# Four-stage attention decoder over 16 batches with context cross-attention

A Trainium2 kernel in Tile, and a series of changes to it. Each change is traced through the code, then its result is given.

The kernel keeps the activations of 16 batches in four resident tiles `xs[g]` and updates them in place through layers of self-attention, cross-attention and feed-forward blocks, followed by a gated scan and a last attention over the context. TensorE does the matmuls, many of them on operands split into a high and a low part, ScalarE the activation functions, and VectorE and GpSimd most of the splits, sums and reductions. Python generators in `Flow` hold projections, epilogues and key/value loads, and the main loops step them between score tiles, so the order of steps is the order of the emitted code. Tiles come from pools with few slots per tag, and the framework derives semaphores and slot waits from the accesses.

## The inputs

The reference program's inputs, by name, type and shape:

~~~text
x: float32 [16, 100, 256]
ctx_1024: float32 [16, 361, 256]
L0_xattn_sa_q_W: float32 [256, 256]
L0_xattn_sa_q_b: float32 [256]
L0_xattn_sa_k_W: float32 [256, 256]
L0_xattn_sa_k_b: float32 [256]
L0_xattn_sa_v_W: float32 [256, 256]
L0_xattn_sa_v_b: float32 [256]
L0_xattn_ca_q_W: float32 [256, 256]
L0_xattn_ca_q_b: float32 [256]
L0_xattn_ca_k_W: float32 [256, 256]
L0_xattn_ca_k_b: float32 [256]
L0_xattn_ca_v_W: float32 [256, 256]
L0_xattn_ca_v_b: float32 [256]
L0_xattn_m_Wq: float32 [16, 16, 256]
L0_xattn_m_bq: float32 [16, 16]
L0_xattn_m_Wk: float32 [16, 16, 256]
L0_xattn_m_bk: float32 [16, 16]
L0_xattn_m_Wv: float32 [16, 16, 256]
L0_xattn_m_bv: float32 [16, 16]
L0_xattn_m_Wo: float32 [256, 256]
L0_xattn_m_bo: float32 [256]
L0_xattn_c_Wq: float32 [16, 16, 256]
L0_xattn_c_bq: float32 [16, 16]
L0_xattn_c_Wk: float32 [16, 16, 256]
L0_xattn_c_bk: float32 [16, 16]
L0_xattn_c_Wv: float32 [16, 16, 256]
L0_xattn_c_bv: float32 [16, 16]
L0_xattn_c_Wo: float32 [256, 256]
L0_xattn_c_bo: float32 [256]
L0_xattn_ff_W1: float32 [1024, 256]
L0_xattn_ff_b1: float32 [1024]
L0_xattn_ff_W2: float32 [256, 1024]
L0_xattn_ff_b2: float32 [256]
L0_xattn_ln1_g: float32 [256]
L0_xattn_ln1_b: float32 [256]
L0_xattn_ln2_g: float32 [256]
L0_xattn_ln2_b: float32 [256]
L0_xattn_ln3_g: float32 [256]
L0_xattn_ln3_b: float32 [256]
L1_xattn_sa_wq: float32 [256, 256]
L1_xattn_sa_wk: float32 [256, 256]
L1_xattn_sa_wv: float32 [256, 256]
L1_xattn_sa_wo: float32 [256, 256]
L1_xattn_samlp_wg: float32 [256, 1024]
L1_xattn_samlp_wu: float32 [256, 1024]
L1_xattn_samlp_wd: float32 [1024, 256]
L1_xattn_ca_wq: float32 [256, 256]
L1_xattn_ca_wk: float32 [256, 256]
L1_xattn_ca_wv: float32 [256, 256]
L1_xattn_ca_wo: float32 [256, 256]
L1_xattn_camlp_wg: float32 [256, 1024]
L1_xattn_camlp_wu: float32 [256, 1024]
L1_xattn_camlp_wd: float32 [1024, 256]
L2_xattn_norm1_scale: float32 [256]
L2_xattn_norm2_scale: float32 [256]
L2_xattn_Wq: float32 [256, 256]
L2_xattn_bq: float32 [256]
L2_xattn_Wk: float32 [256, 256]
L2_xattn_bk: float32 [256]
L2_xattn_Wv: float32 [256, 256]
L2_xattn_bv: float32 [256]
L2_xattn_Wz: float32 [256, 256]
L2_xattn_bz: float32 [256]
L2_xattn_Wgz: float32 [256, 256]
L2_xattn_bgz: float32 [256]
L2_xattn_Wgh: float32 [256, 256]
L2_xattn_bgh: float32 [256]
L2_xattn_Wg1: float32 [256, 64]
L2_xattn_bg1: float32 [64]
L2_xattn_Wg2: float32 [64, 256]
L2_xattn_bg2: float32 [256]
L2_xattn_Wgc1: float32 [256, 64]
L2_xattn_bgc1: float32 [64]
L2_xattn_Wgc2: float32 [64, 256]
L2_xattn_bgc2: float32 [256]
L2_xattn_Awq: float32 [256, 256]
L2_xattn_abq: float32 [256]
L2_xattn_Awk: float32 [256, 256]
L2_xattn_abk: float32 [256]
L2_xattn_Awv: float32 [256, 256]
L2_xattn_abv: float32 [256]
L2_xattn_Awo: float32 [256, 256]
L2_xattn_abo: float32 [256]
L2_xattn_Wf1: float32 [256, 1024]
L2_xattn_bf1: float32 [1024]
L2_xattn_Wf2: float32 [1024, 256]
L2_xattn_bf2: float32 [256]
L3_xattn_trans_W: float32 [512, 256]
L3_xattn_trans_b: float32 [256]
~~~

## The kernel

This version passes the check below. Parts that the changes do not touch are left out, as marked.

~~~python
import math
from contextlib import ExitStack
import concourse.bass as bass
import concourse.tile as tile
from concourse import mybir
from concourse.masks import make_identity
from concourse._compat import with_exitstack
F32 = mybir.dt.float32
F32R = mybir.dt.float32r
BF16 = mybir.dt.bfloat16
AF = mybir.ActivationFunctionType
ALU = mybir.AluOpType
AX = mybir.AxisListType
PSUM = bass.MemoryType.PSUM
DRAM = bass.MemoryType.DRAM
P = 128
NB, S, T, D = 16, 100, 361, 256
TC, NTC = 121, 3
TP = TC * NTC
TE = T + 1
TX = 364
FF = 1024
NG, GB = 4, 4
GT = GB * S
HT = GT // 2
NEG = -1.0e30
VECS = [
# ... lines 28 to 34 left out
VCOL, NVEC = {}, 0
# ... lines 36 to 39 left out
def tile_chain(ctx: ExitStack, tc: tile.TileContext, a: dict, out: bass.AP):
    nc = tc.nc
    const = ctx.enter_context(tc.tile_pool(name="const", bufs=1))
    small = ctx.enter_context(tc.tile_pool(name="small", bufs=4))
    dram = ctx.enter_context(tc.tile_pool(name="dram", bufs=2, space=DRAM))
    stage = ctx.enter_context(tc.tile_pool(name="stage", bufs=3))
    pairs = ctx.enter_context(tc.tile_pool(name="pairs", bufs=4))
    tmp = ctx.enter_context(tc.tile_pool(name="tmp", bufs=3))
    att = ctx.enter_context(tc.tile_pool(name="att", bufs=2))
    with tc.tile_pool(name="warm", bufs=1, space=PSUM) as wps, tc.tile_pool(name="warm_s", bufs=1) as wsb:
        one = wsb.tile([P, 512], BF16, name="one")
        nc.vector.memset(one, 1.0)
        junk = wps.tile([P, 512], F32, name="junk")
        for _ in range(20):
            nc.tensor.matmul(junk, lhsT=one[:, :P], rhs=one, start=True, stop=True)
    vec = const.tile([P, NVEC], F32, name="vec")
    nc.sync.dma_start(vec, a["vecs"])
    def vcol(name, c, rows=P):
        k = VCOL[name] + c
        return vec[:rows, k : k + 1]
    def vspan(name, n, rows=P):
        k = VCOL[name]
        return vec[:rows, k : k + n]
    xT = a["xT"].rearrange("(c p) t -> p c t", p=P)
    xs = []
    for g in range(NG):
        xs.append(const.tile([P, 2, GT], F32, name=f"x{g}"))
    def load_x(g):
        nc.sync.dma_start(xs[g], xT[:, :, g * GT : (g + 1) * GT])
    ident = const.tile([P, P], F32, name="ident")
    make_identity(nc, ident)
    identr = const.tile([S, S], F32R, name="identr")
    nc.gpsimd.tensor_copy(identr, ident[:S, :S])
    ones = const.tile([P, P], F32, name="ones")
    nc.gpsimd.memset(ones, 1.0 / D)
    eps5 = const.tile([P, 1], F32, name="eps5")
    nc.gpsimd.memset(eps5, 1e-5)
    eps6 = const.tile([P, 1], F32, name="eps6")
    nc.gpsimd.memset(eps6, 1e-6)
    zero = tmp.tile([S, 4, S], F32, tag="t3", name="zero")
    nc.gpsimd.memset(zero, 0.0)
    mask = const.tile([S, 4, S], F32R, name="mask")
    nc.gpsimd.affine_select(
        out=zero, in_=zero, compare_op=ALU.is_ge, fill=NEG, base=0, pattern=[[0, 4], [-1, S]], channel_multiplier=1
    )
    nc.gpsimd.tensor_copy(mask, zero)
    pexp = [const.tile([S, 4 * S], F32, name=f"P{i}") for i in range(6)]
    vals = []
    for i in range(2):
        t = const.tile([TC, NTC, 512], F32, name=f"va{i}")
        nc.gpsimd.memset(t, 0.0)
        vals.append(t)
    vals4 = [t[:, :, i * D : (i + 1) * D] for t in vals for i in range(2)]
    turns = {}
    def turn(key, of):
        turns[key] = turns.get(key, -1) + 1
        return of[turns[key] % len(of)]
    def wide(v):
        return bass.AP(tensor=v.tensor, offset=v.offset, ap=[list(v.ap[0]), [64, 8], [48, 2], [1, 16]])
    class Flow:
        def __init__(self):
            self.q, self.got, self.each = [], {}, None
        def put(self, key, gen):
            self.q.append((key, gen))
        def front(self, key, gen):
            self.q.insert(0, (key, gen))
        def step(self):
            key, gen = self.q[0]
            try:
                next(gen)
            except StopIteration as r:
                self.q.pop(0)
                self.got[key] = r.value
        def tick(self):
            if self.each:
                self.each()
            if self.q:
                self.step()
        def need(self, key):
            while key not in self.got:
                self.step()
            return self.got.pop(key)
        def drain(self):
            while self.q:
                self.step()
    flow = Flow()
    table = ["ln"]
    nc.scalar.preload_act_table_set("natural_log_exp_and_others")
    NPT = 7
    def clear_pads():
        for t in pexp:
            nc.gpsimd.memset(t[:, T:TP], 0.0)
    def mm(dst, ps):
        n = len(ps)
        for i, (l, r) in enumerate(ps):
            nc.tensor.matmul(dst, lhsT=l, rhs=r, start=i == 0, stop=i == n - 1)
    def mm3(dst, ps, first=True, last=True):
        ms = []
        for (lh, ll), (rh, rl) in ps:
            ms += [(lh, rh), (lh, rl), (ll, rh)]
        n = len(ms)
        for i, (l, r) in enumerate(ms):
            nc.tensor.matmul(dst, lhsT=l, rhs=r, start=first and i == 0, stop=last and i == n - 1)
    def part(t, *i):
        return t[:, 0][(slice(None),) + i], t[:, 1][(slice(None),) + i]
    def split(hi, lo, src, fast=False):
        nc.vector.tensor_copy(hi, src)
        if fast:
            nc.vector.tensor_tensor(lo, src, hi, ALU.subtract)
        else:
            nc.gpsimd.tensor_tensor(lo, src, hi, ALU.subtract)
    def split_ps(hi, lo, src, bias=None, scale=None):
        if bias is not None:
            nc.scalar.activation(hi, src, AF.Identity, bias=bias)
            nc.vector.scalar_tensor_tensor(lo, src, bias, hi, ALU.add, ALU.subtract)
        else:
            s = 1.0 if scale is None else scale
            nc.scalar.activation(hi, src, AF.Copy, scale=s)
            nc.vector.scalar_tensor_tensor(lo, src, s, hi, ALU.mult, ALU.subtract)
    def pair(tag="xp", pool=None, name="xp"):
        return (pool or pairs).tile([P, 2, 2, GT], F32R, tag=tag, name=name)
    def split_x(x, fast=True):
        t = pair()
        for c in range(2):
            split(t[:, 0, c, :], t[:, 1, c, :], x[:, c, :], fast or c == 0)
        return t
    def gcols(t):
        return lambda k: part(t, k, slice(None))
    flip = [0]
    def unit_tile(wp):
        return wp.tile([P, 2, 2, D], F32R, tag="w", name="w")
    def load_raw(view):
        raw = stage.tile([P, 2, D], F32, tag="raw", name="raw")
        nc.sync.dma_start(raw, view.rearrange("(c p) n -> p c n", p=P))
        return raw
    def unit(wp, view, scale=None, t=None):
        raw = load_raw(view)
        t = unit_tile(wp) if t is None else t
        flip[0] ^= 1
        s = 1.0 if scale is None else scale
        if flip[0]:
            nc.scalar.activation(t[:, 0], raw, AF.Copy, scale=s)
        elif scale is None:
            nc.vector.tensor_copy(t[:, 0], raw)
        else:
            nc.vector.tensor_scalar(t[:, 0], raw, s, None, ALU.mult)
        if scale is None:
            nc.gpsimd.tensor_tensor(t[:, 1], raw, t[:, 0], ALU.subtract)
        else:
            nc.vector.scalar_tensor_tensor(t[:, 1], raw, s, t[:, 0], ALU.mult, ALU.subtract)
        return t
    def units_up(wp, name):
        return [unit(wp, a[name][:, j * D : (j + 1) * D]) for j in range(FF // D)]
    def units_down(wp, name, scale=None):
        return [unit(wp, a[name][j * D : (j + 1) * D, :], scale) for j in range(FF // D)]
    def wcols(w, k, c):
        return part(w, k, slice(c * P, (c + 1) * P))
    def fuse(ps, t, left, right, n=D, at=0, scale=None):
        for ci in range(2):
            b = ps.tile([P, 512], F32, tag="mm", name="fuse_ps")
            mm(b[:, :n], [(left[:, k, ci * P : (ci + 1) * P], right[:, k, :n]) for k in range(2)])
            split_ps(t[:, 0, ci, at : at + n], t[:, 1, ci, at : at + n], b[:, :n], scale=scale)
    def fuse_bias(ps, dst, w, v, add, chunks, rows=P, at=0):
        b = ps.tile([P, 512], F32, tag="mm", name="fuseb_ps")
        for c in range(chunks):
            mm(b[at : at + rows, c : c + 1], [(w[:, k, c * P : c * P + rows], v(k)) for k in range(2)])
        nc.vector.tensor_tensor(dst[at : at + rows, :chunks], b[at : at + rows, :chunks], add, ALU.add)
    def linear(ps, w, x, to, tag="mm"):
        for c in range(2):
            b = ps.tile([P, 512], F32, tag=tag, name="lin_ps")
            mm3(b[:, :GT], [(wcols(w, k, c), x(k)) for k in range(2)])
            to(c, b[:, :GT])
            yield
    def out_residual(ps, w, o, x, bias):
        def to(c, b):
            if bias is None:
                nc.vector.tensor_tensor(x[:, c, :], b, x[:, c, :], ALU.add)
            else:
                nc.vector.scalar_tensor_tensor(x[:, c, :], b, bias(c), x[:, c, :], ALU.add, ALU.add)
        yield from linear(ps, w, gcols(o), to)
    def run(gen):
        for _ in gen:
            pass
    def rstd_of(ps, src, eps):
        sq = tmp.tile([P, 2, GT], F32, tag="t3", name="sq")
        for c in range(2):
            nc.gpsimd.tensor_tensor(sq[:, c, :], src[:, c, :], src[:, c, :], ALU.mult)
        nc.gpsimd.tensor_tensor(sq[:, 0, :], sq[:, 0, :], sq[:, 1, :], ALU.add)
        yield
        yield
        yield
        v = ps.tile([P, 512], F32, tag="mm", name="var_ps")
        mm(v[:, :GT], [(ones, sq[:, 0, :])])
        r = tmp.tile([P, GT], F32, tag="t1", name="rstd")
        if table[0] != "ln":
            nc.scalar.preload_act_table_set("natural_log_exp_and_others")
            table[0] = "ln"
        nc.scalar.activation(r, v[:, :GT], AF.Ln, bias=eps)
        nc.scalar.activation(r, r, AF.Exp, scale=-0.5)
        yield
        return r
    def layernorm(ps, x, gname, bname):
        s = tmp.tile([P, GT], F32, tag="t1", name="lnsum")
        nc.gpsimd.tensor_tensor(s, x[:, 0, :], x[:, 1, :], ALU.add)
        yield
        yield
        m = ps.tile([P, 512], F32, tag="mm", name="mean_ps")
        mm(m[:, :GT], [(ones, s)])
        xc = tmp.tile([P, 2, GT], F32, tag="t3", name="xc")
        for c in range(2):
            nc.vector.tensor_tensor(xc[:, c, :], x[:, c, :], m[:, :GT], ALU.subtract)
        rstd = yield from rstd_of(ps, xc, eps5)
        for c in range(2):
            nc.vector.scalar_tensor_tensor(xc[:, c, :], xc[:, c, :], vcol(gname, c), rstd, ALU.mult, ALU.mult)
            nc.gpsimd.tensor_scalar(x[:, c, :], xc[:, c, :], vcol(bname, c), None, ALU.add)
            yield
    def rmsnorm(ps, x, sname):
        rstd = yield from rstd_of(ps, x, eps6)
        n = tmp.tile([P, 2, GT], F32, tag="t3", name="rmsn")
        t = pair()
        for c in range(2):
            nc.vector.scalar_tensor_tensor(n[:, c, :], x[:, c, :], vcol(sname, c), rstd, ALU.mult, ALU.mult)
            split(t[:, 0, c, :], t[:, 1, c, :], n[:, c, :], fast=c == 0)
        yield
        return t
    def load_stack(t, dr, at, n, order, e):
        if e == 16:
            v = dr.rearrange("l (c h e) t -> l h e c t", h=2, e=16)
            for hh in range(2):
                for s, l in enumerate(order):
                    r = 64 * hh + 16 * s
                    nc.sync.dma_start(t[r : r + 16, :, :n].bitcast(F32), v[l, hh][:, :, at : at + n])
        else:
            v = dr.rearrange("l (h e) t -> l e h t", e=32)
            for s, l in enumerate(order):
                nc.sync.dma_start(t[32 * s : 32 * s + 32, :, :n].bitcast(F32), v[l][:, :, at : at + n])
    QO, KO = (0, 1, 0, 1), (0, 0, 1, 1)
    def to_dram(src, n, tag):
        dr = dram.tile([2, D, n], F32, tag=tag, name=tag)
        nc.sync.dma_start(dr.rearrange("l (c p) t -> p l c t", p=P), src[:, :, :, :n].bitcast(F32))
        return dr
    def project(ps, w, x, bias=None, tag="kc"):
        t = pair(tag, att, tag)
        yield from linear(
            ps, w, x, lambda c, b: split_ps(t[:, 0, c, :], t[:, 1, c, :], b, None if bias is None else bias(c))
        )
        return t
    def recips(ps, sums, nh):
        e = D // nh
        rs = small.tile([S, nh, 1], F32, tag="rs", name="rs")
        nc.vector.reciprocal(rs[:, :, 0], sums[:, :nh])
        rx = att.tile([S, nh, e], F32, tag="rx", name="rx")
# ... lines 292 to 295 left out
        tp = ps.tile([P, 512], F32, tag="tp", name="rT_ps")
        for c in range(2):
            nc.tensor.transpose(tp[:, c * S : (c + 1) * S], rf[:, c * P : (c + 1) * P], ident[:S, :S])
        rT = att.tile([P, 2 * S], F32, tag="rT", name="rT")
        nc.scalar.copy(rT, tp[:, : 2 * S])
        return rT
    def normalise(o, rT, oP, bl):
        of = att.tile([P, 2, S], F32, tag="of", name="of")
        nc.vector.tensor_tensor(
            of, o[:, : 2 * S].rearrange("p (c s) -> p c s", c=2), rT.rearrange("p (c s) -> p c s", c=2), ALU.mult
        )
        sl = slice(bl * S, (bl + 1) * S)
        split(oP[:, 0, :, sl], oP[:, 1, :, sl], of)
    def head_units(nh):
        if nh == 16:
            return [[8 * c + i + 2 * j for j in range(4)] for c in range(2) for i in range(2)]
        return [list(range(4 * u, 4 * u + 4)) for u in range(nh // 4)]
    def place(h, nh):
        if nh == 16:
            c, i, j = h // 8, h % 2, (h % 8) // 2
            return c, slice(32 * j, 32 * j + 32), slice(32 * h, 32 * h + 32), i == 0, i == 1
        e = D // nh
        c, j = h * e // P, (h * e) % P
        return c, slice(j, j + e), slice(h * e, (h + 1) * e), True, True
    def values(o, hs, nh, va, rows, pT, n):
        if nh == 4 and len(hs) == 4:
            for u in range(2):
                values(o, hs[2 * u : 2 * u + 2], nh, va, rows, lambda k, i: pT(k, 2 * u + i), n)
            return
        for k in range(n):
            for i, h in enumerate(hs):
                c, r, cols, new, end = place(h, nh)
                nc.tensor.matmul(
                    o[r, c * S : (c + 1) * S], lhsT=va[:rows, k, cols], rhs=pT(k, i),
                    start=new and k == 0, stop=end and k == n - 1,
                )
    def evac(dst, src, act):
        if act:
            nc.scalar.copy(dst, src)
        else:
            nc.vector.tensor_copy(dst, src)
    def cross_phase(ps, nh, pro, load_kv, score, epi, act_of, after=None):
# ... lines 338 to 344 left out
        def later(n, f):
            todo.setdefault(now[0] + n, []).append(f)
        def transposes(b, u, i, pt):
            tp = ps.tile([P, 512], F32, tag="tp", name="pT_ps")
            for c in range(NTC):
                nc.tensor.transpose(tp[:TC, c * S : (c + 1) * S], pt[:, c * TC : (c + 1) * TC], ident[:S, :S])
            pT = att.tile([P, 4 * S], F32, tag="pT", name="pT", bufs=NPT)
            evac(pT[:TC, : NTC * S], tp[:TC, : NTC * S], turn("ev", act_of))
            state[b, u][i] = pT
            if i == 3:
                later(2, lambda: weigh(b, u))
        def weigh(b, u):
            if u == 0:
                outs[b] = ps.tile([P, 512], F32, tag="o", name="o_ps")
            pTs = state.pop((b, u))
            values(outs[b], units[u], nh, kv[b][1], TC, lambda k, i: pTs[i][:TC, k * S : (k + 1) * S], NTC)
            if u == nh // 4 - 1:
                g, bl = b // GB, b % GB
                normalise(outs.pop(b), rT.pop(b), q[g, "o"], bl)
                kv.pop(b)
                if bl == GB - 1:
                    flow.put(("e", g), epi(g, q[g, "o"]))
        def reciprocals(b, sums):
            def run():
                rT[b] = yield from recips(ps, sums, nh)
            gen = run()
            def step():
                if next(gen, gen) is not gen:
                    later(1, step)
            step()
        todo, now = {}, [0]
        lag = 3
        for n in range(len(seq) + 16):
            now[0] = n
            if n < len(seq):
                b, u, i = seq[n]
                g, bl = b // GB, b % GB
                if u == 0 and i == 0:
                    if bl == 0:
                        q[g] = flow.need(("q", g))
                        q[g, "o"] = pair(name="oP")
                        if g + 1 < NG:
                            flow.put(("q", g + 1), pro(g + 1))
                        elif after is not None:
                            flow.put(*after)
                    kv[b] = flow.need(("kv", b))
                    sums = small.tile([S, 16], F32, tag="sums", name="sums")
                if (u, i) == ((2, 2) if nh == 16 else (0, 0)) and b + 1 < NB:
                    flow.front(("kv", b + 1), load_kv(b + 1))
                if i == 0:
                    state[b, u] = {}
                h = units[u][i]
                sc = ps.tile([P, 512], F32, tag="sc", name="sc")
                score(q[g], bl, kv[b][0], h, sc)
                nm = small.tile([S, 1], F32, tag="nm1", name="nm1", bufs=6)
                nc.vector.tensor_reduce(nm, sc[:S, :T], AX.X, ALU.max, negate=True)
                pt = turn("P", pexp)
                nc.scalar.activation(pt[:, :T], sc[:S, :T], AF.Exp, bias=nm, accum_out=sums[:, h : h + 1])
                later(lag, lambda b=b, u=u, i=i, pt=pt: transposes(b, u, i, pt))
                if u == nh // 4 - 1 and i == 3:
                    later(1, lambda b=b, sums=sums: reciprocals(b, sums))
            for f in todo.pop(n, []):
# ... lines 407 to 409 left out
    def split_context():
        for b in range(NB):
            raw = tmp.tile([P, 2, TX], F32, tag="t3", name="craw")
            nc.sync.dma_start(
                raw, a["ctxT"].rearrange("(c p) t -> p c t", p=P)[:, :, b * TX : (b + 1) * TX]
            )
            cx = att.tile([P, 2, 2, TX], F32R, tag="cx", name="cx")
            nc.vector.tensor_copy(cx[:, 0], raw)
            nc.gpsimd.tensor_tensor(cx[:, 1], raw, cx[:, 0], ALU.subtract)
            cparts.append(to_dram(cx, TX, f"cx{b}"))
            yield
    def load_context(b):
        cx = att.tile([P, 2, 2, TX], F32R, tag="cx", name="cx")
        nc.sync.dma_start(
            cx.bitcast(F32), cparts[b].rearrange("l (c p) t -> p l c t", p=P)
        )
        return cx
    def context_k(ps, cx, wk, bias):
        t = pair("kc", att, "kc")
        for c in range(2):
            q = ps.tile([P, 512], F32, tag="mm", name="k_ps")
            mm3(q[:, :TE], [(wcols(wk, k, c), part(cx, k, slice(0, TE))) for k in range(2)])
            split_ps(t[:, 0, c, :TE], t[:, 1, c, :TE], q[:, :TE], None if bias is None else bias(c))
        return t
    def context_v(ps, cx, wv, nh):
        va = turn("va", vals) if nh == 16 else turn("va4", vals4)
        for c in range(NTC):
            q = ps.tile([P, 512], F32, tag=("sc", "mm", "mm")[c], name="v_ps")
            sl = slice(c * TC, (c + 1) * TC)
            mm3(q[:TC, :D], [(part(cx, k, sl), part(wv, k, slice(0, D))) for k in range(2)])
            if nh == 16:
                evac(wide(va[:, c, :]), q[:TC, :D].rearrange("p (a i e) -> p a i e", i=2, e=16), c != 0)
            else:
                evac(va[:, c, :D], q[:TC, :D], c != 0)
        return va
    def stacked_q(qdr, e):
        qs = []
        for h in range(2):
            t = att.tile([P, 8, HT], F32R, tag="sq", name="sq")
            load_stack(t, qdr, h * HT, HT, QO, e)
            qs.append(t)
        return qs
    def stacked_kv(ps, b, wk, wv, kbias, nh):
        e = D // nh
        cx = load_context(b)
        yield
        k = context_k(ps, cx, wk, kbias)
        kdr = to_dram(k, TE, "kdr")
        ks = att.tile([P, 8, TE], F32R, tag="ks", name="ks")
        load_stack(ks, kdr, 0, TE, KO, e)
        va = context_v(ps, cx, wv, nh)
        return ks, va
    def stacked_score(e):
        def score(qs, bl, ks, h, sc):
            j, r = (h // 2, slice(64 * (h % 2), 64 * (h % 2) + 64)) if e == 16 else (h, slice(0, P))
            at = (bl % 2) * S
            nc.tensor.matmul(
                sc[:S, :TE], lhsT=qs[bl // 2][r, j, at : at + S], rhs=ks[r, j, :TE], start=True, stop=True
            )
        return score
    def wide_kv(ps, b, wk, wv):
        cx = load_context(b)
        yield
        k = context_k(ps, cx, wk, None)
        va = context_v(ps, cx, wv, 4)
        return k, va
    def wide_score(q, bl, k, h, sc):
        r, c = slice(64 * (h % 2), 64 * (h % 2) + 64), h // 2
        sl = slice(bl * S, (bl + 1) * S)
        mm3(sc[:S, :TE], [((q[r, 0, c, sl], q[r, 1, c, sl]), (k[r, 0, c, :TE], k[r, 1, c, :TE]))])
    def self_phase(ps, nh, pro, w, score, epi, causal, beside=None):
# ... lines 481 to 485 left out
        def later(n, f):
            todo.setdefault(now[0] + n, []).append(f)
        def transposes(b, u, pt):
            hs = units[u]
            n = len(hs)
            tp = ps.tile([P, 512], F32, tag="tp", name="pT_ps")
            for i in range(n):
                nc.tensor.transpose(tp[:S, i * S : (i + 1) * S], pt[:, i * S : (i + 1) * S], ident[:S, :S])
            pT = att.tile([P, 4 * S], F32, tag="pT", name="pT", bufs=NPT)
# ... lines 495 to 499 left out
        def weigh(b, u):
            if b not in outs:
                outs[b] = ps.tile([P, 512], F32, tag="o", name="o_ps")
            hs = units[u] if nh == 16 else list(range(4))
            values(outs[b], hs, nh, va[b], S, lambda k_, i: piece.pop((b, hs[i])), 1)
            if u == nu - 1:
                g, bl = b // GB, b % GB
                normalise(outs.pop(b), rT.pop(b), q[g, "o"], bl)
                va.pop(b)
                if bl == GB - 1:
                    flow.put(("e", g), epi(g, q[g, "o"]))
        def reciprocals(b, sums):
            gen = recips(ps, sums, nh)
            next(gen)
            def end():
                try:
                    while True:
                        next(gen)
                except StopIteration as r:
                    rT[b] = r.value
            later(1, end)
        def self_v(b, X):
            bl = b % GB
            sl = slice(bl * S, (bl + 1) * S)
            v = va[b] = turn("va", vals)
            p = ps.tile([P, 512], F32, tag="mm", name="v_ps")
            mm3(p[:S, :D], [(part(X, k, sl), part(w["v"], k, slice(0, D))) for k in range(2)])
            if nh == 16:
                evac(wide(v[:S, 0, :]), p[:S, :D].rearrange("p (a i e) -> p a i e", i=2, e=16), True)
            else:
                evac(v[:S, 0, :D], p[:S, :D], True)
        if not causal:
            flow.put(("q", 0), pro(0))
        for n in range(len(seq) + 6):
            now[0] = n
            if n < len(seq):
# ... lines 536 to 539 left out
                if u == 0:
# ... lines 541 to 548 left out
                    sums = small.tile([S, 16], F32, tag="sums", name="sums")
                sc = ps.tile([P, 512], F32, tag="sc", name="sc")
# ... lines 551 to 556 left out
                nm = small.tile([S, 4], F32, tag="nm", name="nm")
# ... lines 558 to 581 left out
    def hidden_split(hp, kk, h):
        split(hp[:, 0, kk, :], hp[:, 1, kk, :], h, fast=kk == 0)
    def ff_phase(ps, pro, up, w2, b2, after=None, tail=None):
        nj = FF // D
        flow.put(("x", 0), pro(0))
        for g in range(NG):
            X = flow.need(("x", g))
            x = xs[g]
            if g + 1 < NG:
                flow.put(("x", g + 1), pro(g + 1))
            elif after is not None:
                flow.put(*after)
            acc = [ps.tile([P, 512], F32, tag="mm", name="down_ps") for _ in range(2)]
            def down(j, hp):
                for c in range(2):
                    mm3(
                        acc[c][:, :GT], [(wcols(w2[j], kk, c), part(hp, kk, slice(None))) for kk in range(2)],
                        first=j == 0, last=j == nj - 1,
                    )
            before = None
            for j in range(nj):
                hp = pair(name="hp")
                for kk in range(2):
                    h = tmp.tile([P, GT], F32, tag="t1", name="hid")
                    up(X, j, kk, h)
                    hidden_split(hp, kk, h)
                    flow.tick()
                if before is not None:
                    down(*before)
                before = (j, hp)
            if g == NG - 1 and tail is not None:
                flow.put(*tail)
                flow.tick()
            down(*before)
            for c in range(2):
                if b2 is None:
                    nc.vector.tensor_tensor(x[:, c, :], acc[c][:, :GT], x[:, c, :], ALU.add)
                else:
                    nc.vector.scalar_tensor_tensor(
                        x[:, c, :], acc[c][:, :GT], vcol(b2, c), x[:, c, :], ALU.add, ALU.add
                    )
    def gelu_up(ps, func, w1, b1):
        def up(X, j, kk, h):
            b = ps.tile([P, 512], F32, tag="sc", name="up_ps")
            mm3(b[:, :GT], [(wcols(w1[j], k, kk), part(X, k, slice(None))) for k in range(2)])
            nc.scalar.activation(h, b[:, :GT], func, bias=vcol(b1, 2 * j + kk))
            table[0] = "gelu"
        return up
    def swiglu_up(ps, wg, wu):
        def up(X, j, kk, h):
            bs = []
            for w in (wg, wu):
                b = ps.tile([P, 512], F32, tag="sc", name="up_ps")
                mm3(b[:, :GT], [(wcols(w[j], k, kk), part(X, k, slice(None))) for k in range(2)])
                bs.append(b)
            nc.scalar.activation(h, bs[0][:, :GT], AF.Silu)
            table[0] = "silu"
            nc.vector.tensor_tensor(h, h, bs[1][:, :GT], ALU.mult)
        return up
    def psum_main(stack, tags):
        class Ps:
            def __init__(self):
                self.p = {t: stack.enter_context(tc.tile_pool(name=f"ps_{t}", bufs=n, space=PSUM)) for t, n in tags}
            def tile(self, shape, dt, tag, name):
                return self.p[tag].tile(shape, dt, tag=tag, name=name)
        return Ps()
    MAIN = (("sc", 3), ("tp", 2), ("mm", 2), ("o", 1))
    with ExitStack() as st:
        wp = st.enter_context(tc.tile_pool(name="wa", bufs=12))
        ps = psum_main(st, MAIN)
        bias0 = const.tile([P, 16], F32, name="bias0")
        def attention0(pre, m, at, w, bs):
            for i, x in enumerate("qkv"):
                raw = load_raw(a[f"L0_{pre}_{x}_W"])
                nxt = load_raw(a[f"L0_{m}_W{x}T"])
                if pre == "sa" and i == 0:
                    load_x(0)
                w[x] = unit_tile(wp)
                fuse(ps, w[x], raw, nxt, scale=1.0 / 16.0 if x == "q" else None)
                t = bias0[:, at + 2 * i : at + 2 * i + 2]
                fuse_bias(ps, t, nxt, lambda k: vcol(f"{pre}_{x}_b", k), vspan(f"{m}_b{x}", 2), 2)
                if x == "q":
                    nc.vector.tensor_scalar(t, t, 1.0 / 16.0, None, ALU.mult)
                bs[x] = lambda c, t=t: t[:, c : c + 1]
                yield
            raw = load_raw(a[f"L0_{m}_WoT"])
            w["o"] = unit_tile(wp)
            nc.scalar.activation(w["o"][:, 0], raw, AF.Copy)
            nc.gpsimd.tensor_tensor(w["o"][:, 1], raw, w["o"][:, 0], ALU.subtract)
            t = bias0[:, at + 6 : at + 8]
            fuse_bias(ps, t, raw, lambda k: bs["v"](k), vspan(f"{m}_bo", 2), 2)
            bs["o"] = lambda c: t[:, c : c + 1]
            yield
        w, bs, wc, bc = {}, {}, {}, {}
        first = attention0("sa", "m", 0, w, bs)
        next(first)
        next(first)
        load_x(1)
        def split_gen(g):
            X = split_x(xs[g])
            yield
            return X
        def pro_s0(g):
            X = split_x(xs[g])
            yield
            q = yield from project(ps, w["q"], gcols(X), bs["q"])
            qdr = to_dram(q, GT, "qdr")
            k = yield from project(ps, w["k"], gcols(X), bs["k"])
            kdr = to_dram(k, GT, "kgdr")
            qs = stacked_q(qdr, 16)
            ks = []
            for h in range(2):
                t = att.tile([P, 8, TE], F32R, tag="ks", name="ks")
                load_stack(t, kdr, h * HT, HT, KO, 16)
                ks.append(t)
            return X, qs, ks
        def score0(q, bl, h, dst, end):
            r, j = slice(64 * (h % 2), 64 * (h % 2) + 64), h // 2
            sl = slice((bl % 2) * S, (bl % 2) * S + S)
            nc.tensor.matmul(dst, lhsT=q[1][bl // 2][r, j, sl], rhs=q[2][bl // 2][r, j, sl], start=False, stop=end)
        def epi_s0(g, oP):
            yield from out_residual(ps, w["o"], oP, xs[g], bs["o"])
            yield from layernorm(ps, xs[g], "ln1_g", "ln1_b")
        def pro_c0(g):
            X = split_x(xs[g])
            yield
            q = yield from project(ps, wc["q"], gcols(X), bc["q"])
            return stacked_q(to_dram(q, GT, "qdr"), 16)
        def epi_c0(g, oP):
            yield from out_residual(ps, wc["o"], oP, xs[g], bc["o"])
            yield from layernorm(ps, xs[g], "ln2_g", "ln2_b")
        def beside():
            load_x(2)
            load_x(3)
            yield from attention0("ca", "c", 8, wc, bc)
            yield from split_context()
        flow.put(("q", 0), pro_s0(0))
# ... lines 719 to 721 left out
        flow.step()
        next(first)
        self_phase(ps, 16, pro_s0, w, score0, epi_s0, True, beside=beside())
        w1, w2 = units_up(wp, "L0_ff_W1T"), units_down(wp, "L0_ff_W2T")
        cross_phase(
            ps, 16, pro_c0, lambda b: stacked_kv(ps, b, wc["k"], wc["v"], bc["k"], 16), stacked_score(16), epi_c0,
            (0, 1),
        )
        wq = unit(wp, a["L1_sa_wq"], 0.125)
        wk, wv, wo = (unit(wp, a[f"L1_sa_w{x}"]) for x in "kvo")
        ff_phase(ps, split_gen, gelu_up(ps, AF.Gelu, w1, "ff_b1"), w2, "ff_b2")
        def pro_s1(g):
            yield from layernorm(ps, xs[g], "ln3_g", "ln3_b")
            X = split_x(xs[g])
            yield
            q = yield from project(ps, wq, gcols(X), tag="sq")
            k = yield from project(ps, wk, gcols(X), tag="kc")
            return X, q, k
        def score1(Xqk, bl, h, dst, end):
            _, q, k = Xqk
            r, c = slice(64 * (h % 2), 64 * (h % 2) + 64), h // 2
            sl = slice(bl * S, (bl + 1) * S)
            mm3(dst, [((q[r, 0, c, sl], q[r, 1, c, sl]), (k[r, 0, c, sl], k[r, 1, c, sl]))])
        wg, wu = units_up(wp, "L1_samlp_wg"), units_up(wp, "L1_samlp_wu")
        self_phase(ps, 4, pro_s1, {"v": wv}, score1, lambda g, oP: out_residual(ps, wo, oP, xs[g], None), False)
        wd = units_down(wp, "L1_samlp_wd")
        ff_phase(ps, split_gen, swiglu_up(ps, wg, wu), wd, None)
        wq1 = unit(wp, a["L1_ca_wq"], 0.125)
        wk1, wv1, wo1 = (unit(wp, a[f"L1_ca_w{x}"]) for x in "kvo")
        def pro_c1(g):
            X = split_x(xs[g])
            yield
            return (yield from project(ps, wq1, gcols(X), tag="sq"))
        wg1, wu1 = units_up(wp, "L1_camlp_wg"), units_up(wp, "L1_camlp_wu")
        cross_phase(
            ps, 4, pro_c1, lambda b: wide_kv(ps, b, wk1, wv1), wide_score,
            lambda g, oP: out_residual(ps, wo1, oP, xs[g], None), (0, 1),
        )
        wd1 = units_down(wp, "L1_camlp_wd")
        ff_phase(ps, split_gen, swiglu_up(ps, wg1, wu1), wd1, None)
        flow.drain()
    with ExitStack() as st2:
        l2 = st2.enter_context(tc.tile_pool(name="l2", bufs=1))
        wp = st2.enter_context(tc.tile_pool(name="wb", bufs=2))
        sw = l2.tile([P, 8], F32, name="sw")
        bqh, bg1, bo2, bgz, bz = sw[:, 0:2], sw[:, 2:3], sw[:, 3:5], sw[:, 5:7], l2.tile([P, 2], F32, name="bz")
        zt = l2.tile([P, 2, NB, S], F32, name="zt")
        gt = l2.tile([P, 2, NB, S], F32, name="gt")
        ht = l2.tile([P, 2, NB, S], F32, name="ht")
        def grp(t, c, g):
            return t[:, c, g * GB : (g + 1) * GB, :].rearrange("p b s -> p (b s)")
        qdrs = []
        with ExitStack() as st:
            ps = psum_main(st, (("mm", 4), ("sc", 4)))
            space = [att.tile([P, 8, TE], F32R, tag="ks", name="l2w").rearrange("p h t -> p (h t)") for _ in range(2)]
            def cut(i, at, n):
                return space[i][:, at : at + 4 * n].rearrange("p (l k n) -> p l k n", l=2, k=2)
            wqh, wz, wgz, wv1 = cut(0, 0, D), cut(0, 4 * D, D), cut(1, 0, D), cut(1, 4 * D, D)
            wg1 = cut(0, 8 * D, P)
            raw, nxt = load_raw(a["L2_WqT"]), load_raw(a["L2_Awq"])
            fuse(ps, wqh, raw, nxt, scale=1.0 / math.sqrt(32.0))
            fuse_bias(ps, bqh, nxt, lambda k: vcol("bq", k), vspan("abq", 2), 2)
            nc.vector.tensor_scalar(bqh, bqh, 1.0 / math.sqrt(32.0), None, ALU.mult)
            sm = l2.tile([P, 2, 2, 64], F32, name="sm")
            for i, (wn, w1n, bn, b1n) in enumerate((("WzT", "Wg1", "bz", "bg1"), ("WkT", "Wgc1", "bk", "bgc1"))):
# ... lines 787 to 789 left out
                fuse_bias(
                    ps, bg1, sm[:, i], lambda k: vcol(bn, k), vspan(b1n, 1)[64 * i : 64 * i + 64], 1, 64, 64 * i
                )
            g2raw = stage.tile([P, 2, D], F32, tag="raw", name="g2raw")[:, 0, :]
# ... lines 794 to 796 left out
            split(wg2[:, 0, :], wg2[:, 1, :], g2raw)
            nc.vector.tensor_scalar(bz, vspan("bz", 2), 0.5, None, ALU.mult)
            nc.vector.tensor_tensor(bgz, vspan("bgz", 2), vspan("bgh", 2), ALU.add)
            unit(wp, a["L2_Wz"], 0.5, wz)
            unit(wp, a["L2_Wgz"], 2.0, wgz)
            unit(wp, a["L2_Wv"], 0.1, wv1)
            awo_raw = load_raw(a["L2_Awo"])
            fuse_bias(ps, bo2, awo_raw, lambda k: vcol("abv", k), vspan("abo", 2), 2)
            nc.vector.scalar_tensor_tensor(bo2, vspan("bv", 2), 0.1, bo2, ALU.mult, ALU.add)
            half2 = l2.tile([P, 4], F32, name="half2")
            nc.vector.tensor_scalar(half2[:, 0:2], vspan("bg2", 2), 0.5, None, ALU.mult)
            nc.vector.tensor_scalar(half2[:, 2:4], vspan("bgc2", 2), 0.5, None, ALU.mult)
            for g in range(NG):
                flow.put(("n", g), rmsnorm(ps, xs[g], "norm1_scale"))
                X = flow.need(("n", g))
                xg = gcols(X)
                b = ps.tile([P, 512], F32, tag="mm", name="g1_ps")
                mm3(b[:, :GT], [(part(wg1, k, slice(None)), xg(k)) for k in range(2)])
                h = tmp.tile([P, GT], F32, tag="t1", name="gh")
                nc.scalar.activation(h, b[:, :GT], AF.Gelu_apprx_tanh, bias=bg1)
                table[0] = "gelu"
                hp = pair(name="gp")[:, :, 0, :]
                split(hp[:, 0, :], hp[:, 1, :], h)
                zp = pair(name="zp")
                def to_z(c, b):
                    bias = bz[:, c : c + 1]
                    nc.scalar.activation(grp(zt, c, g), b, AF.Identity, bias=bias)
                    split(zp[:, 0, c, :], zp[:, 1, c, :], grp(zt, c, g))
                run(linear(ps, wz, xg, to_z))
                run(linear(
                    ps, wgz, gcols(zp),
                    lambda c, b: nc.scalar.activation(grp(ht, c, g), b, AF.Identity, bias=bgz[:, c : c + 1]),
                ))
                run(out_residual(ps, wv1, X, xs[g], lambda c: bo2[:, c : c + 1]))
                flow.put("qp", project(ps, wqh, xg, lambda c: bqh[:, c : c + 1]))
                qp = flow.need("qp")
                dr = dram.tile([2, D, GT], F32, tag=f"q2_{g}", name=f"q2_{g}")
                nc.sync.dma_start(dr.rearrange("l (c p) t -> p l c t", p=P), qp.bitcast(F32))
                qdrs.append(dr)
                for c in range(2):
                    ts = []
                    for i in range(2):
                        r = slice(64 * i, 64 * i + 64)
                        b = ps.tile([P, 512], F32, tag="sc", name="g2_ps")
                        cs = slice(c * P, (c + 1) * P)
                        mm3(b[:, :GT], [((wg2[r, 0, cs], wg2[r, 1, cs]), (hp[r, 0, :], hp[r, 1, :]))])
                        t = tmp.tile([P, GT], F32, tag="t1", name="th")
# ... lines 844 to 851 left out
        with ExitStack() as st:
            ps = psum_main(st, (("sc", 2), ("tp", 2), ("mm", 1), ("o", 1), ("h", 2)))
            wgh = load_raw(a["L2_Wgh"])
            def scan():
                for t in range(S):
                    th = small.tile([P, 2, NB], F32, tag="th", name="th")
# ... lines 858 to 864 left out
                    b = ps.tile([P, 512], F32, tag="h", name="h_ps")
# ... lines 866 to 874 left out
                    da = small.tile([P, 2, NB], F32, tag="da", name="da")
                    nc.vector.scalar_tensor_tensor(da, h, -0.5, zt[:, :, :, t], ALU.mult, ALU.add)
                    db = small.tile([P, 2, NB], F32, tag="db", name="db")
# ... lines 878 to 883 left out
            def pro_c2(g):
                yield
                return stacked_q(qdrs[g], 32)
# ... lines 887 to 898 left out
    with ExitStack() as st:
        wp = st.enter_context(tc.tile_pool(name="wc", bufs=11))
# ... lines 901 to 907 left out
        for g in range(NG):
            X = split_x(xs[g])
            ti = pair(name="ti")
            for bl in range(GB):
# ... lines 912 to 914 left out
                ct = att.tile([TC, NTC, D], F32, tag="sq", name="ct")
                nc.sync.dma_start(ct, a["ctxp"][b].rearrange("(c p) d -> p c d", p=TC))
                sc = ps.tile([P, 512], F32, tag="sc", name="sc")
                mm3(sc[:S, :TE], [(part(X, k, sl), part(cx, k, slice(0, TE))) for k in range(2)])
                nm = small.tile([S, 4], F32, tag="nm", name="nm")
# ... lines 920 to 924 left out
                tp = ps.tile([P, 512], F32, tag="tp", name="pT_ps")
                for c in range(NTC):
                    nc.tensor.transpose(tp[:TC, c * S : (c + 1) * S], pt[:, c * TC : (c + 1) * TC], ident[:S, :S])
                pT = att.tile([P, 4 * S], F32, tag="pT", name="pT", bufs=NPT)
                evac(pT[:TC, : NTC * S], tp[:TC, : NTC * S], True)
                o = ps.tile([P, 512], F32, tag="o", name="ti_ps")
# ... lines 931 to 936 left out
            y = tmp.tile([P, 2, GT], F32, tag="t3", name="y")
            for c in range(2):
                b = ps.tile([P, 512], F32, tag="mm", name="y_ps")
# ... lines 940 to 949 left out
    def f(name):
        return np.asarray(i[name])
    def col(v, n):
        v = v.reshape(-1)
        p = np.zeros((n * P,), np.float32)
        p[: v.size] = v
        return p.reshape(n, P).T
    def vec(name):
        for pre in ("L0_xattn_", "L2_xattn_", "L3_xattn_"):
            if pre + name in i:
                v = f(pre + name)
                if name == "bgc1":
                    return np.concatenate([np.zeros((64,), np.float32), v])
                return v
        raise KeyError(name)
# ... lines 965 to 989 left out
def kernel(**inputs):
# ... lines 991 to 996 left out
    for name, v in _lay_out(inputs).items():
        arrays[f"in_{name}"] = v
        aps[name] = nc.dram_tensor(f"in_{name}", v.shape, mybir.dt.from_np(v.dtype), kind="ExternalInput").ap()
    out = nc.dram_tensor("out_0", (D, NB * S), F32, kind="ExternalOutput").ap()
# ... lines 1001 to 1005 left out
~~~

## The check

Each version is built for the chip and then run in the instruction-level simulator with its race detector on. The run must end, and the outputs must be finite and agree with the reference within bounds. A version can fail by a data race (a PSUM bank conflict among them), a semaphore race, a deadlock, NaN or inf, wrong values, a read of memory that it has not written, or a refusal by the build. The simulator fills memory that was never written with NaN and refuses most reads of bytes that still belong to an earlier tile. Tile gives a tile its slot at its first write; tiles of one tag take their slots in the order in which the code first writes them, while other ready work may be reordered; a deadlock over slots is found when the kernel is built.

## Change 1, to the kernel above

~~~diff
--- before.py
+++ after.py
@@ -222,18 +222,12 @@
             pass
     def rstd_of(ps, src, eps):
         sq = tmp.tile([P, 2, GT], F32, tag="t3", name="sq")
-        for c in range(2):
-            nc.gpsimd.tensor_tensor(sq[:, c, :], src[:, c, :], src[:, c, :], ALU.mult)
-        nc.gpsimd.tensor_tensor(sq[:, 0, :], sq[:, 0, :], sq[:, 1, :], ALU.add)
-        yield
-        yield
+        nc.scalar.activation(sq, src, AF.Square)
+        nc.vector.tensor_tensor(sq[:, 0, :], sq[:, 0, :], sq[:, 1, :], ALU.add)
         yield
         v = ps.tile([P, 512], F32, tag="mm", name="var_ps")
         mm(v[:, :GT], [(ones, sq[:, 0, :])])
         r = tmp.tile([P, GT], F32, tag="t1", name="rstd")
-        if table[0] != "ln":
-            nc.scalar.preload_act_table_set("natural_log_exp_and_others")
-            table[0] = "ln"
         nc.scalar.activation(r, v[:, :GT], AF.Ln, bias=eps)
         nc.scalar.activation(r, r, AF.Exp, scale=-0.5)
         yield
@@ -625,7 +619,6 @@
             b = ps.tile([P, 512], F32, tag="sc", name="up_ps")
             mm3(b[:, :GT], [(wcols(w1[j], k, kk), part(X, k, slice(None))) for k in range(2)])
             nc.scalar.activation(h, b[:, :GT], func, bias=vcol(b1, 2 * j + kk))
-            table[0] = "gelu"
         return up
     def swiglu_up(ps, wg, wu):
         def up(X, j, kk, h):
~~~

The change computes the squares in `rstd_of` with one ScalarE activation and their sum on VectorE, drops two `yield`s, and removes the table preload there and two `table[0]` assignments. Two things are to be checked: whether the `Ln` and `Exp` activations run with a table set that holds them, and whether the shorter `rstd_of` leaves the "mm", "t1" and "t3" tiles a slot order that can complete.

`rstd_of` now goes straight from the variance matmul to `AF.Ln` and `AF.Exp`. The deleted `if table[0] != "ln":` was where the list was read, and `table = ["ln"]` is still defined for the assignments that stay. The page "ScalarE: Activation LUTs" of the Trainium skill states that a back-end pass puts a table load before every activation that needs one. So `Ln`, `Exp` and the new `Square` have their sets without the preload.

The two dropped `yield`s stood directly beside a third, so the steps they bounded were empty and the order inside the generator is unchanged. At the `yield` that remains, `layernorm` holds `xc` and `sq`, two of three "t3" slots; `craw` in `split_context` is read out before its own `yield`. At the next one `rstd` is its only "t1" tile, of three. `mean_ps` is read by both subtractions and `var_ps` by `Ln` in the step that writes them, so no "mm" tile is held over a suspension. `ff_phase` does hold two, but its `flow.need(("x", 0))` first finishes any epilogue queued ahead, and its calls in layers 0 and 1 queue `split_gen`, which writes none, while its last call queues `rmsnorm`, whose `var_ps` is written and read before the group's first `down`. Each slot is released earlier in code than it is asked for again.

Verdict: it passes the check.

Result: the version passed the check.

## Change 2, to the kernel above

~~~diff
--- before.py
+++ after.py
@@ -442,10 +442,15 @@
             else:
                 evac(va[:, c, :D], q[:TC, :D], c != 0)
         return va
+    def stack_tile(tag, n):
+        if extra and turn(tag, (0, 0, 1)):
+            return extra[0].tile([P, 8, HT], F32R, tag=tag + "3", name=tag + "3")
+        return att.tile([P, 8, n], F32R, tag=tag, name=tag)
+    extra = []
     def stacked_q(qdr, e):
         qs = []
         for h in range(2):
-            t = att.tile([P, 8, HT], F32R, tag="sq", name="sq")
+            t = stack_tile("sq", HT)
             load_stack(t, qdr, h * HT, HT, QO, e)
             qs.append(t)
         return qs
@@ -625,7 +630,6 @@
             b = ps.tile([P, 512], F32, tag="sc", name="up_ps")
             mm3(b[:, :GT], [(wcols(w1[j], k, kk), part(X, k, slice(None))) for k in range(2)])
             nc.scalar.activation(h, b[:, :GT], func, bias=vcol(b1, 2 * j + kk))
-            table[0] = "gelu"
         return up
     def swiglu_up(ps, wg, wu):
         def up(X, j, kk, h):
@@ -635,7 +639,6 @@
                 mm3(b[:, :GT], [(wcols(w[j], k, kk), part(X, k, slice(None))) for k in range(2)])
                 bs.append(b)
             nc.scalar.activation(h, bs[0][:, :GT], AF.Silu)
-            table[0] = "silu"
             nc.vector.tensor_tensor(h, h, bs[1][:, :GT], ALU.mult)
         return up
     def psum_main(stack, tags):
@@ -647,8 +650,10 @@
         return Ps()
     MAIN = (("sc", 3), ("tp", 2), ("mm", 2), ("o", 1))
     with ExitStack() as st:
-        wp = st.enter_context(tc.tile_pool(name="wa", bufs=12))
         ps = psum_main(st, MAIN)
+        wp = st.enter_context(tc.tile_pool(name="wa", bufs=8))
+        st_extra = ExitStack()
+        extra.append(st_extra.enter_context(tc.tile_pool(name="extra", bufs=1)))
         bias0 = const.tile([P, 16], F32, name="bias0")
         def attention0(pre, m, at, w, bs):
             for i, x in enumerate("qkv"):
@@ -691,7 +696,7 @@
             qs = stacked_q(qdr, 16)
             ks = []
             for h in range(2):
-                t = att.tile([P, 8, TE], F32R, tag="ks", name="ks")
+                t = stack_tile("ks", TE)
                 load_stack(t, kdr, h * HT, HT, KO, 16)
                 ks.append(t)
             return X, qs, ks
@@ -722,13 +727,23 @@
         flow.step()
         next(first)
         self_phase(ps, 16, pro_s0, w, score0, epi_s0, True, beside=beside())
-        w1, w2 = units_up(wp, "L0_ff_W1T"), units_down(wp, "L0_ff_W2T")
+        w1 = units_up(wp, "L0_ff_W1T")
         cross_phase(
             ps, 16, pro_c0, lambda b: stacked_kv(ps, b, wc["k"], wc["v"], bc["k"], 16), stacked_score(16), epi_c0,
             (0, 1),
         )
-        wq = unit(wp, a["L1_sa_wq"], 0.125)
-        wk, wv, wo = (unit(wp, a[f"L1_sa_w{x}"]) for x in "kvo")
+        extra.clear()
+        st_extra.close()
+        wx = st.enter_context(tc.tile_pool(name="wx", bufs=4))
+        w2 = units_down(wx, "L0_ff_W2T")
+        wu = units_up(wp, "L1_samlp_wu")
+        def attention1(pre):
+            ts = []
+            for i in range(2):
+                t = att.tile([P, 8, TE], F32R, tag="ks", name="l1w").rearrange("p h t -> p (h t)")
+                ts += [t[:, k * 4 * D : (k + 1) * 4 * D].rearrange("p (l k n) -> p l k n", l=2, k=2) for k in range(2)]
+            return [unit(None, a[f"L1_{pre}_w{x}"], 0.125 if x == "q" else None, t) for x, t in zip("qkvo", ts)]
+        wq, wk, wv, wo = attention1("sa")
         ff_phase(ps, split_gen, gelu_up(ps, AF.Gelu, w1, "ff_b1"), w2, "ff_b2")
         def pro_s1(g):
             yield from layernorm(ps, xs[g], "ln3_g", "ln3_b")
@@ -742,22 +757,21 @@
             r, c = slice(64 * (h % 2), 64 * (h % 2) + 64), h // 2
             sl = slice(bl * S, (bl + 1) * S)
             mm3(dst, [((q[r, 0, c, sl], q[r, 1, c, sl]), (k[r, 0, c, sl], k[r, 1, c, sl]))])
-        wg, wu = units_up(wp, "L1_samlp_wg"), units_up(wp, "L1_samlp_wu")
+        wg = units_up(wp, "L1_samlp_wg")
+        wd = units_down(wx, "L1_samlp_wd")
         self_phase(ps, 4, pro_s1, {"v": wv}, score1, lambda g, oP: out_residual(ps, wo, oP, xs[g], None), False)
-        wd = units_down(wp, "L1_samlp_wd")
+        wq1, wk1, wv1, wo1 = attention1("ca")
         ff_phase(ps, split_gen, swiglu_up(ps, wg, wu), wd, None)
-        wq1 = unit(wp, a["L1_ca_wq"], 0.125)
-        wk1, wv1, wo1 = (unit(wp, a[f"L1_ca_w{x}"]) for x in "kvo")
         def pro_c1(g):
             X = split_x(xs[g])
             yield
             return (yield from project(ps, wq1, gcols(X), tag="sq"))
         wg1, wu1 = units_up(wp, "L1_camlp_wg"), units_up(wp, "L1_camlp_wu")
+        wd1 = units_down(wx, "L1_camlp_wd")
         cross_phase(
             ps, 4, pro_c1, lambda b: wide_kv(ps, b, wk1, wv1), wide_score,
             lambda g, oP: out_residual(ps, wo1, oP, xs[g], None), (0, 1),
         )
-        wd1 = units_down(wp, "L1_camlp_wd")
         ff_phase(ps, split_gen, swiglu_up(ps, wg1, wu1), wd1, None)
         flow.drain()
     with ExitStack() as st2:
~~~

The change shrinks "wa" to eight slots, adds pools "extra" and "wx", keeps layer-1 attention weights in "ks" tiles, and reorders weight loads. Two things are to be checked: whether the "l1w" tiles of `attention1("ca")` get "ks" slots although group 3's residual reads `wo`, and whether every access to "sq3" and "ks3" stays inside `[P, 8, HT]` and precedes `st_extra.close()`.

`attention1` takes two "ks" tiles of `att`, which has `bufs=2`; the second holds `wv` and `wo`. Two units fill 2 × 1024 elements of the 8 × 362 = 2896 in a tile. `attention1("ca")` stands after `self_phase`, whose last ticks step `("e", 3)`, the reader of `wo`. A slot is freed after all accesses of its tile, so the write of `wv1` waits for that residual. The residual needs `oP`, `wo`, `xs[3]` and "mm" slots. `attention1` writes no "mm" tile, and the residual takes no "ks" or "raw" slot. It is ready work that can be placed first, so no circle closes. In "wa", `w1` takes the slots of `w` and `wu` those of `wc`; there too the last reader in code is an epilogue, which takes no "w" or "raw" slot.

`stacked_q` and `pro_s0` call `stack_tile` and load `n` = `HT` = 200 columns. `score0` and `stacked_score` read 100 columns from 0 or 100, ending at 200. The wide read `ks[r, j, :TE]` falls on the `[P, 8, TE]` tile of `stacked_kv`. `cross_phase` emits its last score before it returns, ahead of `extra.clear()` and `st_extra.close()`; with the list empty, `pro_c2` gets its tiles from `att`.

Verdict: it passes the check.

Result: the version passed the check.

## Change 3, to the kernel above

~~~diff
--- before.py
+++ after.py
@@ -123,8 +123,6 @@
             while self.q:
                 self.step()
     flow = Flow()
-    table = ["ln"]
-    nc.scalar.preload_act_table_set("natural_log_exp_and_others")
     NPT = 7
     def clear_pads():
         for t in pexp:
@@ -231,17 +229,13 @@
         v = ps.tile([P, 512], F32, tag="mm", name="var_ps")
         mm(v[:, :GT], [(ones, sq[:, 0, :])])
         r = tmp.tile([P, GT], F32, tag="t1", name="rstd")
-        if table[0] != "ln":
-            nc.scalar.preload_act_table_set("natural_log_exp_and_others")
-            table[0] = "ln"
         nc.scalar.activation(r, v[:, :GT], AF.Ln, bias=eps)
         nc.scalar.activation(r, r, AF.Exp, scale=-0.5)
         yield
         return r
     def layernorm(ps, x, gname, bname):
         s = tmp.tile([P, GT], F32, tag="t1", name="lnsum")
-        nc.gpsimd.tensor_tensor(s, x[:, 0, :], x[:, 1, :], ALU.add)
-        yield
+        nc.vector.tensor_tensor(s, x[:, 0, :], x[:, 1, :], ALU.add)
         yield
         m = ps.tile([P, 512], F32, tag="mm", name="mean_ps")
         mm(m[:, :GT], [(ones, s)])
@@ -251,8 +245,8 @@
         rstd = yield from rstd_of(ps, xc, eps5)
         for c in range(2):
             nc.vector.scalar_tensor_tensor(xc[:, c, :], xc[:, c, :], vcol(gname, c), rstd, ALU.mult, ALU.mult)
-            nc.gpsimd.tensor_scalar(x[:, c, :], xc[:, c, :], vcol(bname, c), None, ALU.add)
-            yield
+            nc.scalar.activation(x[:, c, :], xc[:, c, :], AF.Identity, bias=vcol(bname, c))
+        yield
     def rmsnorm(ps, x, sname):
         rstd = yield from rstd_of(ps, x, eps6)
         n = tmp.tile([P, 2, GT], F32, tag="t3", name="rmsn")
@@ -625,7 +619,6 @@
             b = ps.tile([P, 512], F32, tag="sc", name="up_ps")
             mm3(b[:, :GT], [(wcols(w1[j], k, kk), part(X, k, slice(None))) for k in range(2)])
             nc.scalar.activation(h, b[:, :GT], func, bias=vcol(b1, 2 * j + kk))
-            table[0] = "gelu"
         return up
     def swiglu_up(ps, wg, wu):
         def up(X, j, kk, h):
@@ -635,7 +628,6 @@
                 mm3(b[:, :GT], [(wcols(w[j], k, kk), part(X, k, slice(None))) for k in range(2)])
                 bs.append(b)
             nc.scalar.activation(h, bs[0][:, :GT], AF.Silu)
-            table[0] = "silu"
             nc.vector.tensor_tensor(h, h, bs[1][:, :GT], ALU.mult)
         return up
     def psum_main(stack, tags):
@@ -814,7 +806,6 @@
                 mm3(b[:, :GT], [(part(wg1, k, slice(None)), xg(k)) for k in range(2)])
                 h = tmp.tile([P, GT], F32, tag="t1", name="gh")
                 nc.scalar.activation(h, b[:, :GT], AF.Gelu_apprx_tanh, bias=bg1)
-                table[0] = "gelu"
                 hp = pair(name="gp")[:, :, 0, :]
                 split(hp[:, 0, :], hp[:, 1, :], h)
                 zp = pair(name="zp")
~~~

The change removes all shown `table` tracking and preloads, moves the sum in `layernorm` to VectorE and its bias add to ScalarE, and drops two of its suspension points. Two things are to be checked: whether every `Ln` and `Exp` still runs with its table set loaded, and whether the fewer `yield`s leave first writes of "mm", "t1" and "t3" tiles in an order that cannot deadlock.

The diff deletes `table = ["ln"]` together with its test in `rstd_of` and the assignments in `gelu_up`, `swiglu_up` and behind `AF.Gelu_apprx_tanh`, so the definition and these uses go at once. After `Gelu`, the `Ln` of "ln3" needs another set. The Trainium skill, in "ScalarE: Activation LUTs", says a back-end pass places a load before each activation that needs one, and lists identity among the functions in every set. `AF.Identity` with `bias=vcol(bname, c)` gives `xc` plus the bias, the sum that GpSimd formed.

The first removed `yield` in `layernorm` bounded an empty step. The closing loop now writes both halves of `x` in one step, and it first-writes no pool tile, since `x` is `xs[g]`. At the suspensions the counts are one "t1" tile (`lnsum`), then two "t3" tiles (`xc`, `sq`), then `xc` with `rstd`; both tags have three slots. `mean_ps` is read by the subtractions and `var_ps` by `Ln` before the next `yield`, and `linear` passes its "mm" tile to `to(c, ...)` before yielding. `ff_phase` holds two "mm" tiles, but its calls in layers 0 and 1 queue `split_gen`, which writes none, and its last call queues `rmsnorm`, whose `var_ps` is written and read before the group's first `down`. With no "mm" tile kept over a generator's suspension, code order itself meets these slot requests.

Verdict: it passes the check.

Result: the version passed the check.

## Change 4, on top of change 1

~~~diff
--- before.py
+++ after.py
@@ -123,8 +123,6 @@
             while self.q:
                 self.step()
     flow = Flow()
-    table = ["ln"]
-    nc.scalar.preload_act_table_set("natural_log_exp_and_others")
     NPT = 7
     def clear_pads():
         for t in pexp:
@@ -234,8 +232,7 @@
         return r
     def layernorm(ps, x, gname, bname):
         s = tmp.tile([P, GT], F32, tag="t1", name="lnsum")
-        nc.gpsimd.tensor_tensor(s, x[:, 0, :], x[:, 1, :], ALU.add)
-        yield
+        nc.vector.tensor_tensor(s, x[:, 0, :], x[:, 1, :], ALU.add)
         yield
         m = ps.tile([P, 512], F32, tag="mm", name="mean_ps")
         mm(m[:, :GT], [(ones, s)])
@@ -628,7 +625,6 @@
                 mm3(b[:, :GT], [(wcols(w[j], k, kk), part(X, k, slice(None))) for k in range(2)])
                 bs.append(b)
             nc.scalar.activation(h, bs[0][:, :GT], AF.Silu)
-            table[0] = "silu"
             nc.vector.tensor_tensor(h, h, bs[1][:, :GT], ALU.mult)
         return up
     def psum_main(stack, tags):
@@ -807,7 +803,6 @@
                 mm3(b[:, :GT], [(part(wg1, k, slice(None)), xg(k)) for k in range(2)])
                 h = tmp.tile([P, GT], F32, tag="t1", name="gh")
                 nc.scalar.activation(h, b[:, :GT], AF.Gelu_apprx_tanh, bias=bg1)
-                table[0] = "gelu"
                 hp = pair(name="gp")[:, :, 0, :]
                 split(hp[:, 0, :], hp[:, 1, :], h)
                 zp = pair(name="zp")
~~~

The change removes the initial table preload, the `table` list and its remaining shown assignments, and moves the sum in `layernorm` to VectorE with one `yield` fewer. Two things are to be checked: whether every `Ln`, `Exp`, `Silu` and Gelu activation runs with its table set loaded and no use of `table` remains, and whether the shorter `layernorm` leaves "mm", "t1" and "t3" slots an order that can complete.

The version it starts from has no `table` test in `rstd_of` and no assignment in `gelu_up`. This diff deletes the list, the assignment after `AF.Silu` and the one after `AF.Gelu_apprx_tanh`, so each printed use leaves with the definition. The page "ScalarE: Activation LUTs" of the Trainium skill puts the loads in a back-end pass, one before every activation that needs it; the initial preload is not needed for the activations to have their sets.

`layernorm` now runs as these steps: write `lnsum`; then `mean_ps`, `xc` and `sq`; then `var_ps` and `rstd`; then one step per half of `x`. At the `yield`s after them "t1" holds 1, 0, 1, 1 and 0 tiles, and "t3" holds 0, 2, 1, 1 and 0, against three slots each. `mean_ps` and `var_ps` are both consumed in the step that fills them, leaving "mm" at 0. A `load_kv` generator put in by `flow.front` can run at such a point; its "mm" tiles `k_ps` and `v_ps` are each read by `split_ps` or `evac` before the next is written. `ff_phase` holds two "mm" tiles, but its calls in layers 0 and 1 queue `split_gen`, which writes none, and its last call queues `rmsnorm`, whose `var_ps` is written and read before the group's first `down`. The removed `yield` bounded an empty step, so none of these tiles is asked for ahead of a reader that must free its slot.

Verdict: it passes the check.

Result: the version passed the check.
